# A change to a kernel

A Trainium2 kernel in Tile for eight cores. Each change is traced through the code before it is run; then its result is given, and at the end why.

## The inputs

From the reference program:

~~~python
kernel_name = 'mk_prb_d1_jaxref_r2_17cfbd'
~~~

The reference program's inputs, by name, type and shape, before any split over the cores:

~~~text
L0_attn_x: bfloat16 [4, 2048, 512]
L0_attn_wq: bfloat16 [512, 512]
L0_attn_wk: bfloat16 [512, 512]
L0_attn_wv: bfloat16 [512, 512]
L0_attn_wo: bfloat16 [512, 512]
L0_ffn_Wq: bfloat16 [512, 512]
L0_ffn_bq: bfloat16 [512]
L0_ffn_Wk: bfloat16 [512, 512]
L0_ffn_bk: bfloat16 [512]
L0_ffn_Wv: bfloat16 [512, 512]
L0_ffn_bv: bfloat16 [512]
L0_ffn_Wp: bfloat16 [512, 512]
L0_ffn_bp: bfloat16 [512]
L0_ffn_Wr: bfloat16 [15, 512]
L0_ffn_br: bfloat16 [15]
L0_ffn_Ws: bfloat16 [2, 512]
L0_ffn_bs: bfloat16 [2]
L0_ffn_temperature: bfloat16 [16, 1, 1]
L0_ffn_query_embedding: bfloat16 [16, 1, 32]
~~~

## The kernel

This version passes the check below. Lines that stand in the diff are not repeated here, as marked.

~~~python
import math
from collections import deque
import numpy as np
import concourse.bass as bass
import concourse.tile as tile
from concourse import mybir
F32 = mybir.dt.float32
BF = mybir.dt.bfloat16
AF = mybir.ActivationFunctionType
OP = mybir.AluOpType
AX = mybir.AxisListType
D = 512
NH = 16
HD = 32
CH = ("core_a", "core_b")
T = 1024
TK = 2048
NT = T // 128
NKT = TK // 128
EPS_ATT = 1e-6
EPS_LN = 1e-5
def BC(ap, axis, n):
    shape = list(ap.shape)
    shape[axis] = n
    return ap.broadcast_to(shape)
def input_shard_spec():
    return {"L0_attn_x": (CH, None, None)}
def kernel(tc, ins, outs):
    nc = tc.nc
    out = outs[0]
    x = ins["L0_attn_x"]
    groups = [list(range(8))]
    pe, dve, act, pool, sp = nc.tensor, nc.vector, nc.scalar, nc.gpsimd, nc.sync
    import contextlib
    es = contextlib.ExitStack()
    with es:
        def sb(name, bufs=1):
            return es.enter_context(tc.sbuf_pool(name=name, bufs=bufs))
        const = sb("const")
        big = sb("big")
        ps_s = es.enter_context(tc.psum_pool(name="ps_s", bufs=2))
        ps_a = es.enter_context(tc.psum_pool(name="ps_a", bufs=1))
        ps_o = es.enter_context(tc.psum_pool(name="ps_o", bufs=1))
# ... lines 44 to 95 stand in the diff
        pool.affine_select(out=ident[:], in_=ident[:], pattern=[[-1, 128]], base=0, channel_multiplier=1,
                           compare_op=OP.is_equal, fill=0.0)
        caus = const.tile([128, 128], BF, name="caus")
        pool.memset(caus[:], 1.0)
        pool.affine_select(out=caus[:], in_=caus[:], pattern=[[1, 128]], base=0, channel_multiplier=-1,
                           compare_op=OP.is_ge, fill=0.0)
        bmask = const.tile([128, 4, 33], BF, name="bmask")
# ... lines 103 to 126 stand in the diff
        vl = big.tile([128, NT, NH, 33], BF, name="vl")
        pool.memset(vl[:, :, :, 32:33], 1.0)
        hn = big.tile([128, NT, D], BF, name="hn")
        rden = big.tile([128, NH, NT], F32, name="rden")
        rr = big.tile([128, NT, D], BF, name="rr")
        WT = {}
        WpT = big.tile([128, 4, D], BF, name="WpT")
        wrsT = const.tile([128, 4, 17], BF, name="wrsT")
        mv = const.tile([128, 16, 2], F32, name="mv")
        rst = const.tile([128, 16], F32, name="rst")
# ... lines 137 to 147 stand in the diff
            if head_mode[0]:
                rot[0] = (rot[0] + 1) % 4
                if rot[0] < 2:
                    return ps_s.tile(shape, dt, name="S", tag="S")
                if rot[0] == 2:
                    return ps_a.tile(shape, dt, name="A", tag="A")
            return ps_o.tile(shape, dt, name="O", tag="O")
        evac_i = [0]
        def copy(out, in_):
            evac_i[0] += 1
            if head_mode[0] and evac_i[0] % 2:
                act.copy(out=out, in_=in_)
            else:
                dve.tensor_copy(out=out, in_=in_)
        def ln_stats(src, t):
            st = wk4.tile([128, 6], F32, name="bst")
            dve.bn_stats(out=st[:], in_=src)
            dve.bn_aggr(out=mv[:, t, :], in_=st[:])
# ... lines 166 to 175 stand in the diff
            for c in range(4):
                pe.transpose(p[:, c, :], xn[:, c * 128:(c + 1) * 128], ident[:])
            copy(xnT[:, :, t * 128:(t + 1) * 128], p[:])
# ... lines 179 to 185 stand in the diff
                WT[k] = wk2.tile([128, 4, 128], BF, name="t" + k)
                copy(WT[k][:], p[:])
        def wrs_T():
            p = psum_o([128, 4, 18], BF)
            for c in range(4):
# ... lines 191 to 211 stand in the diff
                for c in range(4):
                    pe.matmul(p[:, tt, :, :], lhsT=xnT[:, c, (4 * n + tt) * 128:(4 * n + tt + 1) * 128],
# ... lines 214 to 272 stand in the diff
        S, P = {}, {}
        acc = {}
# ... lines 275 to 286 stand in the diff
            P[i] = pp.tile([128, 3, 512], BF, name="P")
            act.activation(out=P[i][:, 0:n, :], in_=S[i][:, 0:n, :], func=AF.Exp)
        fin_q = []
# ... lines 290 to 302 stand in the diff
                    dve.reciprocal(out=rden[:, h, t0:t0 + nq], in_=a[:, :, 32])
                    dve.tensor_tensor(out=hn[:, t0:t0 + nq, h * 32:(h + 1) * 32], in0=a[:, :, 0:32],
                                      in1=BC(rden[:, h, t0:t0 + nq].rearrange("p (t o) -> p t o", o=1), 2, 32),
                                      op=OP.mult)
                    if blocks[bid][3] is not None:
                        fin_q.append(blocks[bid][3])
        lqT, lkT, qbd, kna = {}, {}, {}, {}
        Sbd = {}
        stot = big.tile([128, 4, 132], BF, name="stot")
        later = deque()
        qbds = [big.tile([128, 2, 4, 128], BF, name=f"qbd{i}") for i in range(4)]
        for i in range(4):
            pool.memset(qbds[i][:], 0.0)
        def lp_round(which, g, n):
            if which == "wq":
                lqT[g, n] = plq.tile([128, 512], BF, name="lq")
                d = lqT[g, n][:]
            else:
                if n == 0:
                    lkT[g] = big.tile([128, T], BF, name=f"lk{g}")
                d = lkT[g][:, n * 512:(n + 1) * 512]
            p = psum_o([128, 512], F32)
            for c in range(4):
                pe.matmul(p[:], lhsT=wat[which][:, c, g * 128:(g + 1) * 128], rhs=xnT[:, c, n * 512:(n + 1) * 512],
                          start=(c == 0), stop=(c == 3))
            xs = wk2.tile([128, 512], BF, name="lxs")
            dve.tensor_copy(out=xs[:], in_=p[:])
            def fin():
                e = wk2.tile([128, 512], BF, name="lxe")
                act.activation(out=e[:], in_=xs[:], func=AF.Exp)
                pool.tensor_scalar(out=e[:], in0=e[:], scalar1=1.0, scalar2=None, op0=OP.min)
                dve.scalar_tensor_tensor(out=d, in0=xs[:], scalar=1.0, in1=e[:], op0=OP.add, op1=OP.max)
            later.append(fin)
        def lv_round(t):
            p = psum_o([128, 512], F32)
            for c in range(4):
                pe.matmul(p[:], lhsT=xnT[:, c, t * 128:(t + 1) * 128], rhs=wat["wv"][:, c, :],
                          start=(c == 0), stop=(c == 3))
            dve.tensor_copy(out=vl[:, t, :, 0:32], in_=p[:].rearrange("p (h d) -> p h d", d=32))
        def flush():
            while later:
                later.popleft()()
        def kn_round(g):
            flush()
            p = psum_o([128, 8, 128], BF)
            for t in range(8):
                pe.transpose(p[:, t, :], lkT[g][:, t * 128:(t + 1) * 128], ident[:])
            kna[g] = wk1.tile([128, 8, 128], BF, name="kna")
            dve.tensor_copy(out=kna[g][:], in_=p[:])
        srun = {}
        def delta_round(g, cs):
            p = psum_o([128, len(cs), 132], F32)
            if cs[0] == 0:
                Sbd[g] = big.tile([128, NT, 132], BF, name=f"Sbd{g}")
            for i, c in enumerate(cs):
                pe.matmul(p[:, i, :], lhsT=kna[g][:, c, :], rhs=vl[:, c, 4 * g:4 * g + 4, :], start=True, stop=True)
            for i, c in enumerate(cs):
                nxt = wk4.tile([128, 132], F32, name="srun")
                if c == 0:
                    dve.tensor_tensor(out=nxt[:], in0=p[:, i, :], in1=bmask[:].rearrange("p h e -> p (h e)"), op=OP.mult)
                else:
                    dve.tensor_tensor(out=nxt[:], in0=p[:, i, :], in1=srun[g][:], op=OP.add)
                srun[g] = nxt
                dst = Sbd[g][:, c + 1, :] if c < NT - 1 else stot[:, g, :]
                pool.tensor_tensor(out=dst, in0=nxt[:], in1=bmask[:].rearrange("p h e -> p (h e)"), op=OP.mult)
        base = big.tile([128, 4, 132], BF, name="base")
        g2 = big.tile([128, 2, 528], BF, name="g2")
# ... lines 370 to 376 stand in the diff
                                                     remote_sem=cc.sems[0], repeat="R p f -> S p R f")
                cc.wait_inc(cc.sems[0], inc, acquire=[gath[:]])
        def base_load():
            slot = (pid // 2) * 2
            sp.dma_start(out=g2[:, 1, :], in_=gbox[0][:, bass.ds(slot, 1), :].rearrange("p o f -> p (o f)"))
            sp.dma_start(out=base[:].rearrange("p g e -> p (g e)"),
                         in_=g2[:, bass.ds(half, 1), :].rearrange("p o f -> p (o f)"))
        AT = {}
        linn = {}
        def qbd_load(g, c):
            flush()
            qbd[g] = qbds[g]
            for h in range(4):
                sp.dma_start(out=qbd[g][32 * h:32 * h + 32, :, h, :],
                             in_=lqT[g, c // 4][32 * h:32 * h + 32, (c % 4) * 128:(c % 4 + 2) * 128]
                             .rearrange("p (c t) -> p c t", c=2))
        def a_round(g, c):
            p = psum_o([128, 4, 128], F32)
            pe.matmul(p[:], lhsT=lkT[g][:, c * 128:(c + 1) * 128], rhs=qbd[g][:, c % 2, :, :], start=True, stop=True)
            AT[g, c] = wk4.tile([128, 4, 128], BF, name="AT")
            dve.tensor_tensor(out=AT[g, c][:], in0=p[:],
                              in1=BC(caus[:].rearrange("p (o t) -> p o t", o=1), 1, 4), op=OP.mult)
        def o_round(g, cs):
            p = psum_o([128, len(cs), 4, 33], F32)
            for i, c in enumerate(cs):
                q = lqT[g, c // 4][:, (c % 4) * 128:(c % 4 + 1) * 128]
                pe.matmul(p[:, i, :, :], lhsT=q, rhs=base[:, g, :], start=True, stop=False, skip_group_check=True)
                if c > 0:
                    pe.matmul(p[:, i, :, :], lhsT=q, rhs=Sbd[g][:, c, :], start=False, stop=False, skip_group_check=True)
                for h in range(4):
                    pe.matmul(p[:, i, h, :], lhsT=AT[g, c][:, h, :], rhs=vl[:, c, 4 * g + h, :],
                              start=False, stop=True, skip_group_check=True)
            n = len(cs)
            d = wk2.tile([128, n, 4], F32, name="lden")
            dve.tensor_scalar(out=d[:], in0=p[:, :, :, 32], scalar1=EPS_ATT, scalar2=None, op0=OP.add)
            dve.reciprocal(out=d[:], in_=d[:])
            if g == 0:
                linn[cs[0]] = wk2.tile([128, 2, D], BF, name="linn")
            dve.tensor_tensor(out=linn[cs[0]][:, :, g * 128:(g + 1) * 128].rearrange("p c (h d) -> p c h d", d=32),
                              in0=p[:, :, :, 0:32],
                              in1=BC(d[:].rearrange("p c (h o) -> p c h o", o=1), 3, 32), op=OP.mult)
        def toT(src, t, name):
            p = psum_o([128, 2, 4, 128], BF)
            for i in range(2):
                for c in range(4):
                    pe.transpose(p[:, i, c, :], src[:, i, c * 128:(c + 1) * 128], ident[:])
            d = wk2.tile([128, 2, 4, 128], BF, name=name)
            dve.tensor_copy(out=d[:], in_=p[:])
            return d
        lT = {}
        def linT_round(t):
            lT[t] = toT(linn[t], t, "hT")
        def wo_round(t):
            d = lT[t - t % 2]
            p = psum_o([128, 512], F32)
            for c in range(4):
                pe.matmul(p[:], lhsT=d[:, t % 2, c, :], rhs=wat["wo"][:, c, :], start=(c == 0), stop=(c == 3))
            b = wk1.tile([128, D], F32, name="xbp", tag="sq")
            xt = load_x(own0 + t * 128)
            pool.tensor_tensor(out=b[:], in0=xt[:], in1=bpb[:], op=OP.add)
            dve.tensor_tensor(out=rr[:, t, :], in0=p[:], in1=b[:], op=OP.add)
        hT = {}
        every_n = [0]
        def finish(q0, ql):
            items = []
            t0, n = q0 // 128, ql // 128
            G = wk2.tile([128, 4], F32, name="G")
            hts = {}
            def tr(t):
                hts[t] = toT(hn[:, t:t + 2, :], t, "hT")
                hts[t + 1] = hts[t]
            def logits():
                p = psum_o([128, n, 17], F32)
                for i in range(n):
                    t = t0 + i
                    for c in range(4):
                        pe.matmul(p[:, i, :], lhsT=hts[t][:, t % 2, c, :], rhs=wrsT[:, c, :], start=(c == 0), stop=(c == 3))
                l = wk2.tile([128, n, 17], F32, name="lg")
                dve.tensor_tensor(out=l[:], in0=p[:], in1=BC(b17[:].rearrange("p (o e) -> p o e", o=1), 1, n), op=OP.add)
                m = wk2.tile([128, n, 2], F32, name="lm")
                dve.tensor_reduce(out=m[:, :, 0], in_=l[:, :, 0:2], axis=AX.X, op=OP.max)
                dve.tensor_reduce(out=m[:, :, 1], in_=l[:, :, 2:17], axis=AX.X, op=OP.max)
                dve.tensor_tensor(out=l[:, :, 0:2], in0=l[:, :, 0:2], in1=BC(m[:, :, 0:1], 2, 2), op=OP.subtract)
                dve.tensor_tensor(out=l[:, :, 2:17], in0=l[:, :, 2:17], in1=BC(m[:, :, 1:2], 2, 15), op=OP.subtract)
                e = wk2.tile([128, n, 17], F32, name="le")
                act.activation(out=e[:], in_=l[:], func=AF.Exp)
                z = wk2.tile([128, n, 4], F32, name="lz")
                t8 = wk2.tile([128, n, 8], F32, name="t8")
                for i in range(n):
                    dve.max(out=t8[:, i, :], in_=e[:, i, 2:17])
                dve.tensor_reduce(out=z[:, :, 0], in_=e[:, :, 0:2], axis=AX.X, op=OP.add)
                dve.tensor_reduce(out=z[:, :, 1], in_=e[:, :, 2:17], axis=AX.X, op=OP.add)
                dve.tensor_reduce(out=z[:, :, 2], in_=t8[:, :, 0:3], axis=AX.X, op=OP.add)
                dve.reciprocal(out=z[:, :, 0:2], in_=z[:, :, 0:2])
                sw = wk2.tile([128, n, 2], F32, name="sw")
                dve.tensor_tensor(out=sw[:], in0=e[:, :, 0:2], in1=BC(z[:, :, 0:1], 2, 2), op=OP.mult)
                u = wk2.tile([128, n, 2], F32, name="lu")
                dve.tensor_tensor(out=u[:, :, 0], in0=sw[:, :, 0], in1=sw[:, :, 1], op=OP.add)
                dve.scalar_tensor_tensor(out=u[:, :, 1], in0=z[:, :, 2], scalar=3.0, in1=z[:, :, 1], op0=OP.mult, op1=OP.mult)
                dve.tensor_tensor(out=u[:], in0=u[:], in1=sw[:], op=OP.mult)
                dve.tensor_reduce(out=G[:, 0:n], in_=u[:], axis=AX.X, op=OP.add)
                dve.tensor_scalar(out=G[:, 0:n], in0=G[:, 0:n], scalar1=2.0, scalar2=None, op0=OP.mult)
            mine = wk2.tile([128, 2, D], BF, name="mine")
            def wp(t):
                p = psum_o([128, 512], F32)
                for c in range(4):
                    pe.matmul(p[:], lhsT=hts[t][:, t % 2, c, :], rhs=WpT[:, c, :], start=(c == 0), stop=(c == 3))
# ... lines 484 to 490 stand in the diff
                        remote_sem=cc.sems[0], repeat="R p f -> S p R f")
                    cc.wait_inc(cc.sems[0], inc, acquire=[ev[:]])
                o = out.rearrange("b s f -> (b s) f").rearrange("(r t p) f -> p r t f", r=8, p=128)
                for r in range(8):
                    sp.dma_start(out=o[:, r, t0:t0 + n, :], in_=ev[:, r, :, :])
            for t in range(t0, t0 + n, 2):
                items.append(lambda t=t: tr(t))
            items.append(logits)
            for t in range(t0, t0 + n):
# ... lines 500 to 537 stand in the diff
        def pre(f, *fs):
            def run():
                for q in fs:
# ... lines 541 to 562 stand in the diff
            lin.append(ld(lv_round, t))
        for gg in range(4):
            for n in range(2):
                lin.append(ld(lp_round, "wk", gg, n))
            lin.append(None)
            lin.append(ld(kn_round, gg))
            for cs in ([0, 1, 2], [3, 4, 5], [6, 7]):
                lin.append(ld(delta_round, gg, cs))
        lin.append(pre(xchg, ld(load_wat, "wq"), ld(load_wat, "wo")))
        for n in range(2):
            for g in range(4):
                lin.append(ld(lp_round, "wq", g, n))
            if n == 0:
                lin.append(base_load)
            lin.append(None)
            for c in range(4 * n, 4 * n + 4, 2):
                for g in range(4):
                    lin.append(pre(ld(a_round, g, c), *([ld(qbd_load, gg, c) for gg in range(4)] if g == 0 else [])))
                    lin.append(ld(a_round, g, c + 1))
                    lin.append(ld(o_round, g, [c, c + 1]))
# ... lines 583 to 598 stand in the diff
            if i + 1 < ns:
                emit_qk(i + 1)
            if i > 0:
                emit_pv(i - 1)
            while fin_q:
                q0, ql = fin_q.pop(0)
                for a in range(q0, q0 + ql, 256):
                    bg.extend(finish(a, 256))
            nfin = 30 if i < 140 else 0
            left = len(bg) + len(pq) + nfin
# ... lines 609 to 614 stand in the diff
                    it = bg.popleft()
                if it is not None:
                    it()
        emit_pv(ns - 1)
        while fin_q:
            q0, ql = fin_q.pop(0)
            for a in range(q0, q0 + ql, 256):
                bg.extend(finish(a, 256))
        while later:
            later.popleft()()
        head_mode[0] = True
        while bg:
            it = bg.popleft()
            if it is not None:
                it()
~~~

## The check

Each version is built for the chip and then run in the instruction-level simulator with its race detector on. The run must end, and the outputs must be finite and agree with the reference within bounds. A version can fail by a data race, a semaphore race, a deadlock, NaN or inf, wrong values, a read of memory that it has not written, or a refusal by the build. The simulator fills memory that was never written with NaN and refuses most reads of bytes that still belong to an earlier tile. Tile gives a tile its slot at its first write; tiles of one tag take their slots in the order in which the code first writes them, while other ready work may be reordered; a deadlock over slots is found when the kernel is built.

## Change 1, to the kernel above

~~~diff
--- before.py
+++ after.py
@@ -44,52 +44,53 @@
         es.enter_context(tc.manual_schedule())
         pid = sp.partition_id()
         half = pid % 2
-        px = sb("px", 6)
-        pwn = sb("pwn", 4)
+        px = sb("px", 2)
+        ov = sb("ov")
+        KB = 1024
+        xq = [ov.tile([128, 4, D], BF, name=f"xq{i}", offset=(12 + 4 * i) * KB) for i in range(4)]
         own0 = half * T
         oth0 = T - half * T
-        wn = {}
-        def load_w(k, g, eng):
-            wn[k, g] = pwn.tile([128, D], BF, name="wn")
-            eng.dma_start(out=wn[k, g][:], in_=ins["L0_ffn_" + k][g * 128:(g + 1) * 128, :])
+        wn = {k: ov.tile([128, 4, D], BF, name="n" + k, offset=4 * i * KB) for i, k in enumerate(("Wk", "Wq", "Wv"))}
+        def load_w(k, eng, g0=0, g1=4):
+            eng.dma_start(out=wn[k][:, g0:g1, :],
+                          in_=ins["L0_ffn_" + k][g0 * 128:g1 * 128, :].rearrange("(g p) n -> p g n", p=128))
         def load_x(row):
             xt = px.tile([128, D], BF, name="xt")
             sp.dma_start(out=xt[:], in_=x[0, bass.ds(row, 128), :])
             return xt
-        for k in ("Wk", "Wq", "Wv"):
-            load_w(k, 0, act)
-        xts = {}
-        for t in range(6):
-            xts[t] = load_x(own0 + t * 128)
-        def bcast(name, src, n):
+        def bcast(name, src, n, eng):
             t = const.tile([128, n], BF, name=name)
-            act.dma_start(out=t[:], in_=bass_bcast(src, n))
+            eng.dma_start(out=t[:], in_=bass_bcast(src, n))
             return t
         def bass_bcast(src, n):
             return BC(src.rearrange("(o n) -> o n", o=1), 0, 128)
-        bqb = bcast("bqb", ins["L0_ffn_bq"][:], D)
-        bvb = bcast("bvb", ins["L0_ffn_bv"][:], D)
-        bpb = bcast("bpb", ins["L0_ffn_bp"][:], D)
+        for t in range(4):
+            sp.dma_start(out=xq[0][:, t, :], in_=x[0, bass.ds(own0 + t * 128, 128), :])
+        tmpb = bcast("tmpb", ins["L0_ffn_temperature"][:, 0, 0], NH, act)
+        for k in ("Wq", "Wk", "Wv"):
+            load_w(k, act, 0, 1)
+        qe = const.tile([NH, HD], BF, name="qe")
+        act.dma_start(out=qe[:], in_=ins["L0_ffn_query_embedding"][:, 0, :])
+        bqb = bcast("bqb", ins["L0_ffn_bq"][:], D, act)
+        for i in range(1, 4):
+            row = own0 + i * 512 if i < 2 else oth0 + (i - 2) * 512
+            sp.dma_start(out=xq[i][:], in_=x[0, bass.ds(row, 512), :].rearrange("(t p) n -> p t n", p=128))
+        bvb = bcast("bvb", ins["L0_ffn_bv"][:], D, sp)
+        for k in ("Wq", "Wk", "Wv"):
+            load_w(k, sp, 1, 4)
+        bpb = bcast("bpb", ins["L0_ffn_bp"][:], D, sp)
         b17 = const.tile([128, 17], BF, name="b17")
-        act.dma_start(out=b17[:, 0:2], in_=bass_bcast(ins["L0_ffn_bs"][:], 2))
-        act.dma_start(out=b17[:, 2:17], in_=bass_bcast(ins["L0_ffn_br"][:], 15))
-        tmpb = const.tile([128, NH], BF, name="tmpb")
-        act.dma_start(out=tmpb[:], in_=bass_bcast(ins["L0_ffn_temperature"][:, 0, 0], NH))
-        qet = const.tile([128, 4], BF, name="qet")
-        act.dma_start(out=qet[:], in_=ins["L0_ffn_query_embedding"][:, 0, :].rearrange("(g h) d -> (h d) g", g=4))
-        tpt = const.tile([128, 4], BF, name="tpt")
-        for h in range(4):
-            act.dma_start(
-                out=tpt[h * 32:(h + 1) * 32, :],
-                in_=BC(ins["L0_ffn_temperature"][:, 0, 0].rearrange("(g h o) -> h o g", g=4, o=1)[h], 0, 32))
+        sp.dma_start(out=b17[:, 0:2], in_=bass_bcast(ins["L0_ffn_bs"][:], 2))
+        sp.dma_start(out=b17[:, 2:17], in_=bass_bcast(ins["L0_ffn_br"][:], 15))
+        wrs = const.tile([17, D], BF, name="wrs")
+        sp.dma_start(out=wrs[0:2, :], in_=ins["L0_ffn_Ws"][:, :])
+        sp.dma_start(out=wrs[2:17, :], in_=ins["L0_ffn_Wr"][:, :])
+        xts = {t: xq[t // 4][:, t % 4, :] for t in range(16)}
         wat = {}
         paw = sb("paw", 2)
         def load_wat(k):
             wat[k] = paw.tile([128, 4, D], BF, name="aw")
             sp.dma_start(out=wat[k][:], in_=ins["L0_attn_" + k].rearrange("(c p) n -> p c n", p=128))
-        wrs = const.tile([17, D], BF, name="wrs")
-        act.dma_start(out=wrs[0:2, :], in_=ins["L0_ffn_Ws"][:, :])
-        act.dma_start(out=wrs[2:17, :], in_=ins["L0_ffn_Wr"][:, :])
         ident_np = np.eye(128, dtype=np.float32)
         ident = const.tile([128, 128], BF, name="ident")
         pool.memset(ident[:], 1.0)
@@ -103,24 +104,33 @@
         pool.memset(bmask[:], 0.0)
         for h in range(4):
             pool.memset(bmask[h * 32:(h + 1) * 32, h, :], 1.0)
+        xw = const.tile([128, 512], BF, name="xw")
+        pool.memset(xw[:], 0.0)
         mhalf = const.tile([128, 32], F32, name="mhalf")
         pool.memset(mhalf[:], -0.5)
-        def softplus(src, n, name):
-            a = const.tile([128, n], F32, name=name + "a")
-            e = const.tile([128, n], F32, name=name + "e")
-            r = const.tile([128, n], F32, name=name + "r")
-            dve.tensor_scalar(out=a[:], in0=src, scalar1=-1.0, scalar2=None, op0=OP.mult)
-            dve.tensor_tensor(out=a[:], in0=a[:], in1=src, op=OP.min)
+        epsb = const.tile([128, 2], F32, name="epsb")
+        pool.memset(epsb[:, 0:1], EPS_LN)
+        pool.memset(epsb[:, 1:2], 0.0)
+        spr = const.tile([128, NH], F32, name="spr")
+        qer = const.tile([128, NH], F32, name="qer")
+        def softplus():
+            a = const.tile([128, NH], F32, name="spa")
+            e = const.tile([128, NH], F32, name="spe")
+            pool.tensor_scalar(out=a[:], in0=tmpb[:], scalar1=0.0, scalar2=2.0, op0=OP.min, op1=OP.mult)
+            pool.tensor_tensor(out=a[:], in0=a[:], in1=tmpb[:], op=OP.subtract)
             act.activation(out=e[:], in_=a[:], func=AF.Exp)
-            dve.tensor_scalar(out=e[:], in0=e[:], scalar1=1.0, scalar2=None, op0=OP.add)
+            pool.tensor_scalar(out=e[:], in0=e[:], scalar1=1.0, scalar2=None, op0=OP.add)
             act.activation(out=e[:], in_=e[:], func=AF.Ln)
-            dve.scalar_tensor_tensor(out=r[:], in0=src, scalar=0.0, in1=e[:], op0=OP.max, op1=OP.add)
-            dve.tensor_scalar(out=r[:], in0=r[:], scalar1=1.0 / math.sqrt(HD), scalar2=None, op0=OP.mult)
-            return r
-        spb = softplus(tmpb[:], NH, "spb")
-        spt = softplus(tpt[:], 4, "spt")
-        qesp = const.tile([128, 4], F32, name="qesp")
-        dve.tensor_tensor(out=qesp[:], in0=qet[:], in1=spt[:], op=OP.mult)
+            act.activation(out=a[:, 0:1], in_=epsb[:, 1:2], func=AF.Sqrt)
+            pool.tensor_scalar(out=spr[:], in0=tmpb[:], scalar1=0.0, scalar2=None, op0=OP.max)
+            pool.tensor_tensor(out=spr[:], in0=spr[:], in1=e[:], op=OP.add)
+            pool.tensor_scalar(out=spr[:], in0=spr[:], scalar1=1.0 / math.sqrt(HD), scalar2=None, op0=OP.mult)
+        def rep4(ap):
+            return BC(ap.rearrange("p (o d) -> p o d", o=1), 1, 4)
+        def qe_T():
+            p = psum_o([128, NH], BF)
+            pe.transpose(p[:], rep4(qe[:]), ident[0:NH, 0:NH])
+            dve.tensor_tensor(out=qer[:], in0=p[:], in1=spr[:], op=OP.mult)
         xnT = big.tile([128, 4, TK], BF, name="xnT")
         V = big.tile([128, NKT, NH, 33], BF, name="V")
         pool.memset(V[:, :, :, 32:33], 1.0)
@@ -137,11 +147,10 @@
         wk1 = sb("wk1", 1)
         wk2 = sb("wk2", 2)
         wk4 = sb("wk4", 4)
-        pkr = sb("pkr", 8)
+        pkr = sb("pkr", 2)
         pqr = sb("pqr", 4)
         plq = sb("plq", 5)
         pp = sb("pp", 3)
-        evp = sb("evp", 1)
         head_mode = [True]
         rot = [0]
         def psum_o(shape, dt):
@@ -166,10 +175,20 @@
         def ln_rstd(t0, n):
             pool.tensor_scalar(out=rst[:, t0:t0 + n], in0=mv[:, t0:t0 + n, 1], scalar1=EPS_LN, scalar2=None, op0=OP.add)
             pool.tensor_tensor(out=rst[:, t0:t0 + n], in0=rst[:, t0:t0 + n], in1=mhalf[:, 0:n], op=OP.pow)
-        def ln_norm(src, t):
-            xn = wk4.tile([128, D], BF, name="xn")
-            dve.tensor_scalar(out=xn[:], in0=src, scalar1=mv[:, t, 0:1], scalar2=rst[:, t:t + 1],
-                              op0=OP.subtract, op1=OP.mult)
+        def ln_rstd_act(t0, n):
+            act.activation(out=rst[:, t0:t0 + n], in_=mv[:, t0:t0 + n, 1], func=AF.Sqrt, bias=epsb[:, 0:1])
+            dve.reciprocal(out=rst[:, t0:t0 + n], in_=rst[:, t0:t0 + n])
+        nmr = const.tile([128, 16], F32, name="nmr")
+        def ln_nmr(t0, n):
+            pool.tensor_tensor(out=nmr[:, t0:t0 + n], in0=mv[:, t0:t0 + n, 0], in1=rst[:, t0:t0 + n], op=OP.mult)
+            pool.tensor_scalar(out=nmr[:, t0:t0 + n], in0=nmr[:, t0:t0 + n], scalar1=-1.0, scalar2=None, op0=OP.mult)
+        def ln_norm(t, eng="dve"):
+            xn = wk2.tile([128, D], BF, name="xn")
+            if eng == "act":
+                act.activation(out=xn[:], in_=xts[t], func=AF.Identity, scale=rst[:, t:t + 1], bias=nmr[:, t:t + 1])
+            else:
+                dve.tensor_scalar(out=xn[:], in0=xts[t], scalar1=mv[:, t, 0:1], scalar2=rst[:, t:t + 1],
+                                  op0=OP.subtract, op1=OP.mult)
             return xn
         def ln_T(xn, t):
             p = psum_o([128, 4, 128], BF)
@@ -179,7 +198,7 @@
         def w_T(k, g):
             p = psum_o([128, 4, 128], BF)
             for c in range(4):
-                pe.transpose(p[:, c, :], wn[k, g][:, c * 128:(c + 1) * 128], ident[:])
+                pe.transpose(p[:, c, :], wn[k][:, g, c * 128:(c + 1) * 128], ident[:])
             if k == "Wp":
                 copy(WpT[:, :, g * 128:(g + 1) * 128], p[:])
             else:
@@ -191,21 +210,28 @@
                 pe.transpose(p[:, c, 0:17], wrs[:, c * 128:(c + 1) * 128], ident[0:17, 0:17])
             dve.tensor_copy(out=wrsT[:], in_=p[:, :, 0:17])
         KR, QR = {}, {}
-        KT, QT, qn = {}, {}, {}
-        def k_round(g, n):
-            p = psum_o([128, 512], F32)
+        qn = {}
+        def k_part(n):
+            if n == 0:
+                KR[0] = pkr.tile([128, 4, 512], BF, name="KR")
+            p = psum_o([128, 4, 128], F32)
+            for h in range(4):
+                for c in range(4):
+                    for r in range(4):
+                        pe.matmul(p[32 * r:32 * r + 32, h, :], lhsT=WT["Wk"][:, c, 32 * h:32 * h + 32],
+                                  rhs=xnT[:, c, (4 * n + r) * 128:(4 * n + r + 1) * 128],
+                                  start=(c == 0), stop=(c == 3))
+            copy(KR[0][:, :, n * 128:(n + 1) * 128], p[:])
+        def k_round(g, h):
+            if h == 0:
+                KR[g] = pkr.tile([128, 4, 512], BF, name="KR")
+            p = psum_o([128, 4, 128], F32)
             for c in range(4):
-                pe.matmul(p[:], lhsT=WT["Wk"][:, c, :],
-                          rhs=xnT[:, c, n * 512:(n + 1) * 512], start=(c == 0), stop=(c == 3))
-            kt = wk2.tile([128, 512], BF, name="KT")
-            copy(kt[:], p[:])
-            for h in range(4):
-                hh = g * 4 + h
-                if n == 0:
-                    KR[hh] = pkr.tile([128, 512], BF, name="KR")
                 for r in range(4):
-                    sp.dma_start(out=KR[hh][32 * r:32 * r + 32, n * 128:(n + 1) * 128],
-                                 in_=kt[32 * h:32 * h + 32, r * 128:(r + 1) * 128])
+                    pe.matmul(p[32 * r:32 * r + 32, :, :], lhsT=WT["Wk"][:, c, 32 * h:32 * h + 32],
+                              rhs=xnT[:, c, :].rearrange("p (j r s) -> p r j s", r=4, s=128)[:, r],
+                              start=(c == 0), stop=(c == 3))
+            copy(KR[g][:, h, :], p[:].rearrange("p j s -> p (j s)"))
         def v_round(g, n):
             p = psum_o([128, 4, 4, 32], F32)
             for tt in range(4):
@@ -214,59 +240,68 @@
                               rhs=WT["Wv"][:, c, :], start=(c == 0), stop=(c == 3))
             dve.tensor_tensor(out=V[:, 4 * n:4 * n + 4, 4 * g:4 * g + 4, 0:32], in0=p[:],
                               in1=BC(bvb[:, g * 128:(g + 1) * 128].rearrange("p (o h d) -> p o h d", o=1, d=32), 1, 4), op=OP.add)
-        def q_round(g, n):
+        def q_round(g, n, fast=False):
             p = psum_o([128, 4, 128], F32)
             for tt in range(4):
                 for c in range(4):
                     pe.matmul(p[:, tt, :], lhsT=xnT[:, c, (4 * n + tt) * 128:(4 * n + tt + 1) * 128],
                               rhs=WT["Wq"][:, c, :], start=(c == 0), stop=(c == 3))
+            e = dve if fast else pool
             qf = wk1.tile([128, 16, 32], F32, name="qf")
             dve.tensor_tensor(out=qf[:].rearrange("p (t h) d -> p t (h d)", t=4), in0=p[:],
                               in1=BC(bqb[:, g * 128:(g + 1) * 128].rearrange("p (o n) -> p o n", o=1), 1, 4),
                               op=OP.add)
             sq = wk1.tile([128, 16, 32], F32, name="sq")
-            pool.tensor_tensor(out=sq[:], in0=qf[:], in1=qf[:], op=OP.mult)
+            e.tensor_tensor(out=sq[:], in0=qf[:], in1=qf[:], op=OP.mult)
             ss = wk2.tile([128, 16], F32, name="ss")
             dve.tensor_reduce(out=ss[:], in_=sq[:], axis=AX.X, op=OP.add)
-            pool.tensor_tensor(out=ss[:], in0=ss[:], in1=mhalf[:, 0:16], op=OP.pow)
+            if fast:
+                act.activation(out=ss[:], in_=ss[:], func=AF.Sqrt, bias=epsb[:, 1:2])
+                dve.reciprocal(out=ss[:], in_=ss[:])
+            else:
+                pool.tensor_tensor(out=ss[:], in0=ss[:], in1=mhalf[:, 0:16], op=OP.pow)
             f = wk2.tile([128, 4, 4], F32, name="qfac")
-            pool.tensor_tensor(out=f[:], in0=ss[:].rearrange("p (t h) -> p t h", t=4),
-                               in1=BC(spb[:, 4 * g:4 * g + 4].rearrange("p (o h) -> p o h", o=1), 1, 4), op=OP.mult)
+            e.tensor_tensor(out=f[:], in0=ss[:].rearrange("p (t h) -> p t h", t=4),
+                            in1=BC(spr[:, 4 * g:4 * g + 4].rearrange("p (o h) -> p o h", o=1), 1, 4), op=OP.mult)
             if n == 0:
                 qn[g] = wk1.tile([128, 8, 128], BF, name="qn")
-            pool.tensor_tensor(out=qn[g][:, 4 * n:4 * n + 4, :].rearrange("p t (h d) -> p (t h) d", d=32), in0=qf[:],
-                               in1=BC(f[:].rearrange("p t (h o) -> p (t h) o", o=1), 2, 32), op=OP.mult)
-        def qT_round(g):
-            p = psum_o([128, 8, 128], BF)
-            for t in range(8):
-                pe.transpose(p[:, t, :], qn[g][:, t, :], ident[:])
-            QT[g] = wk2.tile([128, T], BF, name="QT")
-            dve.tensor_scalar(out=QT[g][:].rearrange("p (t n) -> p t n", t=8), in0=p[:],
-                              scalar1=qesp[:, g:g + 1], scalar2=None, op0=OP.add)
-        def q_rep(hh):
+            e.tensor_tensor(out=qn[g][:, 4 * n:4 * n + 4, :].rearrange("p t (h d) -> p (t h) d", d=32), in0=qf[:],
+                            in1=BC(f[:].rearrange("p t (h o) -> p (t h) o", o=1), 2, 32), op=OP.mult)
+        def qr_round(hh, t0=0, n=8):
             g, h = hh // 4, hh % 4
-            QR[hh] = pqr.tile([128, T], BF, name="QR")
-            for r in range(4):
-                sp.dma_start(out=QR[hh][32 * r:32 * r + 32, :], in_=QT[g][32 * h:32 * h + 32, :])
+            p = psum_o([128, n, 128], BF)
+            for t in range(n):
+                pe.transpose(p[:, t, :], rep4(qn[g][:, t0 + t, 32 * h:32 * h + 32]), ident[:])
+            if t0 == 0:
+                QR[hh] = pqr.tile([128, T], BF, name="QR")
+            d = QR[hh][:, t0 * 128:(t0 + n) * 128].rearrange("p (t n) -> p t n", t=n)
+            if head_mode[0] and hh == 1:
+                act.activation(out=d, in_=p[:], func=AF.Identity, bias=qer[:, hh:hh + 1])
+            else:
+                dve.tensor_scalar(out=d, in0=p[:], scalar1=qer[:, hh:hh + 1], scalar2=None, op0=OP.add)
         banks = []
         blocks = []
-        QBL = [[(0, 512), (512, 512)]] * 3 + [[(0, 512), (512, 256), (768, 256)]]
-        order = []
-        for g in range(3):
-            for h in range(4 * g, 4 * g + 4):
-                for qb in QBL[g]:
-                    order.append((h, qb, None))
-        for qb in QBL[3]:
+        def block(h, q0, ql, fin, acc_of=None, a0=0):
+            blocks.append((h, q0, ql, fin, acc_of, a0))
+            return len(blocks) - 1
+        def tiles(ql, js):
+            per = 512 // ql
+            return [[4 * (j + i) + r for i in range(per)] for j in range(js[0], js[1], per) for r in range(4)]
+        ids = [block(h, 0, 512, None, 0, 4 * h) for h in range(3)]
+        for j in range(4):
+            for h in range(3):
+                for kts in tiles(512, (j, j + 1)):
+                    banks.append((ids[h], h, 0, 512, kts, kts[0] == 0, kts[0] == 15))
+        order = [(3, (0, 512), None)] + [(h, (512, 512), None) for h in range(4)]
+        for h in range(4, 12):
+            for qb in ((0, 512), (512, 512)):
+                order.append((h, qb, None))
+        for qb in ((0, 512), (512, 256), (768, 256)):
             for h in range(12, 16):
                 order.append((h, qb, qb if h == 15 else None))
         for (h, (q0, ql), fin) in order:
-            per = 512 // ql
-            lst = []
-            for j in range(0, 4, per):
-                for r in range(4):
-                    lst.append([4 * (j + i) + r for i in range(per)])
-            bid = len(blocks)
-            blocks.append((h, q0, ql, fin))
+            bid = block(h, q0, ql, fin)
+            lst = tiles(ql, (0, 4))
             for i, kts in enumerate(lst):
                 banks.append((bid, h, q0, ql, kts, i == 0, i == len(lst) - 1))
         steps = [banks[i:i + 3] for i in range(0, len(banks), 3)]
@@ -275,12 +310,10 @@
         def emit_qk(i):
             S[i] = ps_s.tile([128, 3, 512], F32, name="S", tag="S")
             for s, (bid, h, q0, ql, kts, first, last) in enumerate(steps[i]):
-                if first and h + 2 < NH and h + 2 not in QR:
-                    q_rep(h + 2)
                 for m, kt in enumerate(kts):
                     r, j = kt % 4, kt // 4
                     pe.matmul(S[i][:, s, m * ql:(m + 1) * ql],
-                              lhsT=KR[h][32 * r:32 * r + 32, j * 128:(j + 1) * 128],
+                              lhsT=KR[h // 4][32 * r:32 * r + 32, h % 4, j * 128:(j + 1) * 128],
                               rhs=QR[h][32 * r:32 * r + 32, q0:q0 + ql], start=True, stop=True)
         def emit_exp(i):
             n = len(steps[i])
@@ -290,13 +323,20 @@
         def emit_pv(i):
             for s, (bid, h, q0, ql, kts, first, last) in enumerate(steps[i]):
                 nq = ql // 128
+                acc_of, a0 = blocks[bid][4:6]
                 if first:
-                    acc[bid] = ps_a.tile([128, nq, 33], F32, name="A", tag="A")
-                a = acc[bid]
+                    if acc_of is None:
+                        acc[bid] = ps_a.tile([128, nq, 33], F32, name="A", tag="A")
+                    elif acc_of == bid:
+                        acc[bid] = ps_a.tile([128, 12, 33], F32, name="A", tag="A")
+                    else:
+                        acc[bid] = acc[acc_of]
+                a = acc[bid][:, a0:a0 + nq, :]
+                opens = acc_of is None or acc_of == bid
                 for m, kt in enumerate(kts):
                     for qt in range(nq):
                         pe.matmul(a[:, qt, :], lhsT=P[i][:, s, m * ql + qt * 128:m * ql + (qt + 1) * 128],
-                                  rhs=V[:, kt, h, :], start=(first and m == 0 and qt == 0),
+                                  rhs=V[:, kt, h, :], start=(opens and first and m == 0 and qt == 0),
                                   stop=(last and m == len(kts) - 1), skip_group_check=True)
                 if last:
                     t0 = q0 // 128
@@ -370,7 +410,7 @@
         pool.memset(g2[:, 0, :], 0.0)
         gbox = []
         def xchg():
-            gath = evp.tile([128, 8, 528], BF, name="every", tag="every")
+            gath = ov.tile([128, 8, 528], BF, name="gath", offset=12 * KB)
             gbox.append(gath)
             with tc.collective(replica_groups=groups, shared_outs=[gath[:]], sems=1) as cc:
                 inc = cc.remote_dma_broadcast_einops(gath[:], stot[:].rearrange("p g e -> p (g e)"),
@@ -484,7 +524,7 @@
                 dve.scalar_tensor_tensor(out=mine[:, t - t0, :], in0=p[:], scalar=G[:, t - t0:t - t0 + 1],
                                          in1=rr[:, t, :], op0=OP.mult, op1=OP.add)
             def send():
-                ev = evp.tile([128, 8, n, D], BF, name="every", tag="every")
+                ev = ov.tile([128, 8, n, D], BF, name="every", offset=0)
                 with tc.collective(replica_groups=groups, shared_outs=[ev[:]], sems=1) as cc:
                     inc = cc.remote_dma_broadcast_einops(
                         ev[:].rearrange("p r t f -> p r (t f)"), mine[:, 0:n, :].rearrange("p t f -> p (t f)"),
@@ -500,38 +540,51 @@
                 items.append(lambda t=t: wp(t))
             items.append(send)
             return items
-        for k in ("Wk", "Wq", "Wv"):
+        def ln_T_group(ts, eng="dve"):
+            prev = None
+            for t in ts:
+                xn = ln_norm(t, eng)
+                if prev is not None:
+                    ln_T(prev, t - 1)
+                prev = xn
+            ln_T(prev, ts[-1])
+        warm = ps_o.tile([128, 512], F32, name="O", tag="O")
+        for i in range(14):
+            pe.matmul(warm[:], lhsT=ident[:], rhs=xw[:], start=True, stop=True)
+        softplus()
+        for k in ("Wq", "Wk", "Wv"):
             w_T(k, 0)
-        nload = [6]
-        def ln_group(ts):
-            for t in ts:
-                ln_stats(xts[t][:], t)
-            ln_rstd(ts[0], len(ts))
-            xns = [ln_norm(xts[t][:], t) for t in ts]
-            for t in ts:
-                m = nload[0]
-                if m < 16:
-                    xts[m] = load_x(own0 + m * 128 if m < 8 else oth0 + (m - 8) * 128)
-                    nload[0] += 1
-            for t, xn in zip(ts, xns):
-                ln_T(xn, t)
-        for t in range(0, 8, 4):
-            ln_group(range(t, t + 4))
-            n = t // 4
-            q_round(0, n)
-            k_round(0, n)
-            v_round(0, n)
-        qT_round(0)
-        q_rep(0)
-        q_rep(1)
-        for t in range(8, 16, 4):
-            ln_group(range(t, t + 4))
-            n = t // 4
-            k_round(0, n)
-            v_round(0, n)
-        for k in ("Wq", "Wk", "Wv"):
-            load_w(k, 1, sp)
+        qe_T()
+        for t in range(4):
+            ln_stats(xts[t], t)
+        ln_rstd_act(0, 4)
+        ln_T_group(range(4))
+        for t in range(4, 6):
+            ln_stats(xts[t], t)
+        q_round(0, 0, True)
+        act.activation(out=nmr[:, 15:16], in_=epsb[:, 1:2], func=AF.Exp)
+        k_part(0)
+        for t in range(6, 8):
+            ln_stats(xts[t], t)
+        ln_rstd(4, 4)
+        ln_nmr(4, 4)
+        for h in range(3):
+            qr_round(h, 0, 4)
+        v_round(0, 0)
+        ln_T_group(range(4, 8), "act")
         head_mode[0] = False
+        early = {0: [], 1: [], 2: []}
+        for n in (1, 2, 3):
+            ts = list(range(4 * n, 4 * n + 4))
+            e = early[n - 1]
+            if n > 1:
+                for t in ts:
+                    e.append(lambda t=t: ln_stats(xts[t], t))
+                e.append(lambda ts=ts: ln_rstd(ts[0], 4))
+                for t in ts:
+                    e.append(lambda t=t: ln_T(ln_norm(t), t))
+            e.append(lambda n=n: k_part(n))
+            e.append(lambda n=n: v_round(0, n))
         bg = deque()
         def ld(f, *a):
             return lambda: f(*a)
@@ -541,22 +594,30 @@
                     q()
                 f()
             return run
-        proj, lin = {}, []
+        first_use, last_use = {}, {}
+        for i, st in enumerate(steps):
+            for b in st:
+                first_use.setdefault(b[1], i)
+                last_use[b[1]] = i
+        pq = deque()
+        pq.append((12, ld(qr_round, 3, 0, 4)))
+        pq.append((12, ld(q_round, 0, 1)))
+        for h in range(4):
+            pq.append((13, ld(qr_round, h, 4, 4)))
         for g in range(1, 4):
-            a = proj[g] = []
+            m = last_use[4 * g - 5] + 2 if g > 1 else 20
             for k in ("Wq", "Wk", "Wv"):
-                nx = [ld(load_w, k, g + 1, sp)] if g < 3 else [ld(load_w, "Wp", ("Wq", "Wk", "Wv").index(k), sp)]
-                if g == 3 and k == "Wv":
-                    nx.append(ld(load_w, "Wp", 3, sp))
-                a.append(pre(ld(w_T, k, g), *nx))
+                pq.append((m, ld(w_T, k, g)))
             for n in range(2):
-                a.append(ld(q_round, g, n))
-            a.append(ld(k_round, g, 0))
-            a.append(ld(qT_round, g))
-            for n in range(1, 4):
-                a.append(ld(k_round, g, n))
+                pq.append((m, ld(q_round, g, n)))
+            pq.append((m, ld(k_round, g, 0)))
             for n in range(4):
-                a.append(ld(v_round, g, n))
+                pq.append((m, ld(v_round, g, n)))
+            pq.append((last_use[4 * g - 4] + 2, ld(qr_round, 4 * g)))
+            for h in range(1, 4):
+                pq.append((m, ld(k_round, g, h)))
+                pq.append((last_use[4 * g - 4 + h] + 2, ld(qr_round, 4 * g + h)))
+        lin = []
         load_wat("wv")
         load_wat("wk")
         for t in range(NT):
@@ -583,16 +644,18 @@
                 lin.append(ld(linT_round, c))
                 lin.append(ld(wo_round, c))
                 lin.append(ld(wo_round, c + 1))
-        tailw = [wrs_T] + [ld(w_T, "Wp", g) for g in range(4)]
-        pq = deque()
-        for g in range(1, 4):
-            pq.extend((43 * (g - 1) + 2, f) for f in proj[g])
+        def wp_load():
+            wn["Wp"] = ov.tile([128, 4, D], BF, name="nWp", offset=24 * KB + 256)
+            load_w("Wp", sp)
+        tailw = [pre(wrs_T, wp_load)] + [ld(w_T, "Wp", g) for g in range(4)]
         bg.extend(lin)
         pq.extend((0, f) for f in tailw)
         ns = len(steps)
-        print("steps", ns, "bg", len(bg))
         emit_qk(0)
         for i in range(ns):
+            if i % 4 == 3 and i // 4 in early:
+                for f in early[i // 4]:
+                    f()
             emit_exp(i)
             if later:
                 later.popleft()()
@@ -609,6 +672,8 @@
             k = 1 if left <= ns - i else 2
             for _ in range(k):
                 it = None
+                if i < 12:
+                    break
                 if pq and pq[0][0] <= i:
                     it = pq.popleft()[1]
                 elif bg:
~~~

### Trace

1. Hunks in order.
 - Loads: `px` goes to 2, `pwn` goes, pool `ov` gets fixed offsets: `wn` at 0/4/8 KiB, `xq0..3` at 12/16/20/24 KiB; DMAs are regrouped on act and sp.
 - Constants: `xw`, `epsb`, `spr`, `qer`; softplus rewritten; `qe_T` added.
 - Pools: `pkr` 8 to 2, `evp` gone.
 - LN: an ACT variant with `nmr`; `xn` moves to `wk2`.
 - `k_part`/`k_round` write `KR` through column tiles; `qr_round` makes replicated QT by transposes; KT/QT DMAs go.
 - Banks: heads 0 to 2 are interleaved over j, sharing one `A` tile.
 - `gath`, `every` and `nWp` sit in `ov` at 12 KiB, 0 and 24.25 KiB.
 - Schedule: `early`, `pq` gates, `i < 12` break.

2. Do the `ov` aliases ever overlap live data? In bytes: `wn` 0 to 12288, `xq` 12288 to 28672, `gath` 12288+8448=20736, `every` 8·2·512·2=16384 from 0, `nWp` 24832 to 28928. `xq` is last read by `ln_norm(15)`, emitted at i=11. `xchg` is in `bg`, untouched before i=12. The last `w_T(k,3)` precedes `wp_load` in the FIFO `pq`, and `every` first comes after the first `fin`. `gath` is read by `base_load`, which precedes every `finish` item in `bg`. Program order is therefore right for each alias, and Tile orders the later tile's first write behind the earlier tile's accesses. The remote writes go through `shared_outs`, as the old shared `every` tag did.

3. Space: 28.25 KiB comes in for `ov`; out go 4 (`px`), 4 (`pwn`), 16 (`evp`), 2 (KT), 4 (QT), 2 (`xn`). `pkr` stays 8 KiB. `xw` adds 1 KiB, the rest is small. Growth is about nil.

4. Softplus: `min(t,0)*2 - t` is -|t|; then ln(1+exp(-|t|)) plus max(t,0), scaled. `tmpb` is broadcast to 128 partitions, so `spr[:,h]` is the head's scale everywhere. `epsb` is memset before the Sqrt that reads it. Pool touches only SBUF here. The Sqrt into `a[:,0:1]` follows Exp's read on the same engine and its result has no reader.

5. `qe_T`: `rep4(qe)` is [16,4,32], so the output is [128,16] with row 32r+d, column h; the identity is 16×16. `qer` = qe·spr per partition. `qr_round` input [128,4,32] gives 128 rows, four copies of 32 dims, plus bias `qer[:,hh]`. That equals the old `qT_round` plus four DMAs. The outputs are BF with even unit-step runs.

6. Does `k_part` break accumulation? For each h, c is outer and r inner, with `start=(c==0)` on `p[32r:32r+32,h,:]`. Four groups are open together, in four quadrants of one bank. The Trainium skill's PSUM page says `first_mm` clears bits over the bank in the written quadrants only, and that groups in different quadrants are independent. h=1 starts after h=0 has finished; only bits are cleared, not data. All use full 128 rows, so these are column tiles, not different row tiles. `KR[0][32r.., h, n*128]` holds tile 4n+r, matching the reader's `r, j = kt%4, kt//4`. `k_round` gives the same layout through "(j r s) -> p r j s".

7. Shared accumulator: ids 0, 1, 2 have `acc_of=0` and `a0` 0, 4, 8; [128,12,33] F32 is 1584 bytes, one bank. Only block 0's first matmul has start, and bank order j=0, h=0, r=0 puts it first. It clears the bank's bits in all quadrants, so heads 1 and 2 overwrite first and then add. At j=3, head 0 is read by VectorE while heads 1 and 2 still have matmuls in that bank. Could that collide? Same-tile, same-bank accesses by two engines are serialized by Tile, and the PSUM page permits a synchronised mid-group read. Reading head 0's columns is complete at kts[0]==15.

8. Early steps: 48 banks make steps 0 to 15, four per j. `early[0]` runs at i=3 before `emit_qk(4)`; `early[1]` at 7 before step 8; `early[2]` at 11 before step 12. xnT tiles 4 to 7 come from the head; 8 to 11 and 12 to 15 are made inside the lists before their `k_part`. `v_round(0,1)` precedes `emit_pv(4)` at i=5. All use `O`, since `head_mode` is off.

9. `pq` deadlines at the slow rate of one per step: i=12 `qr_round(3,0,4)`, 13 `q_round(0,1)`, 14 to 17 second halves of QR. Head 3 begins at bank 48, step 16, emitted at i=15: ready. Head 0's second half begins at bank 64, step 21. Group 1 starts at 20: ten items end at 29, then `qr_round(4)` at 30; head 4 starts at bank 128, step 42, emitted at 41. Head 3 ends in step 42, so QR[7] waits to 44, needed at bank 224, step 74. Group 2 starts at 44, needed at step 85; group 3 at 87, needed at step 128. QR[15] passes at 129 and is needed at bank 432, step 144.

10. Slots: `QR` has 4; QR[4] replaces QR[0] at last_use+2, after its reads are emitted. `KR` has 2; KR[2] comes at 44, after head 3's last step 42, and KR[3] at 87 after head 7's step 85. `qn` has one slot: `q_round(g,0)` follows all `qr_round` of g-1 in the FIFO. `xn` with 2: in `ln_T_group`, xn2's writer follows `ln_T(xn0)`. No writer waits on a reader emitted later.

11. LN: `xts[t]` maps to own rows for 0 to 7, other rows for 8 to 15. `ln_nmr(4,4)` precedes the ACT normalisation, which gives x·rst − mean·rst. The Exp into `nmr[:,15:16]` touches a column nobody reads. `warm` reads `ident` and the memset `xw` and is never read, so its slot is free for the next `O`.

12. Weights: part g=0 on act and 1 to 3 on sp write disjoint slices, each read under `wn[k][:, g]`. `wp_load` runs before `w_T("Wp",g)`, since its item `pre(wrs_T, wp_load)` stands ahead of them in the FIFO `pq`.

13. Row tiles in `emit_qk`: for ql=256, kts of one bank share r, so no two row tiles share a bank in one fill.

14. No fault was found. The riskiest new access is the remote write of `gath` and `every` over `xq` and `wn`; the `i < 12` break plus FIFO order closes it. A smaller remainder is how the builder treats fixed offsets and the broadcast transpose operand; of the latter the Trainium skill does not say. The forecast is a pass.

Verdict before the run: it passes the check (chance of passing: 77 in 100).

### Result

The version was refused by the build.

~~~text
AssertionError: matmul: the stationary operand (lhsT) lowers to [[32, 16], [0, 4], [1, 32]], which must be a [K, M] pattern with exactly one free dimension (got 3 dims including the partition dim); slice or rearrange lhsT so its free dims merge (the compiler back end: "RHS AP can only have one free dimension")
~~~

## Trying a fix

The build refuses a stationary operand with three dims, [[32, 16], [0, 4], [1, 32]]. That is `rep4(qe[:])` in `qe_T`: 16 partitions of row 32, four copies at step 0, then 32 elements. `pe.transpose` passes its input as lhsT, and the [0, 4] and [1, 32] dims cannot merge into one free dimension. `qr_round` passes `rep4(qn[g][...])` with the same two free dims, so it would be refused next. The change's `rep4` line, which returns a broadcast view, is the fault. The four copies have to exist in SBUF as 128 consecutive elements before the transpose. A VectorE copy can read the broadcast view. Its output can share the `sq` slot: 8*128 BF elements are 2048 bytes, as are 16*32 F32, so no space is added.

~~~diff
--- before.py
+++ after.py
@@ -127,8 +127,13 @@
             pool.tensor_scalar(out=spr[:], in0=spr[:], scalar1=1.0 / math.sqrt(HD), scalar2=None, op0=OP.mult)
         def rep4(ap):
-            return BC(ap.rearrange("p (o d) -> p o d", o=1), 1, 4)
+            k, n = ap.shape[0], ap.shape[1]
+            r4 = wk1.tile([128, n, 128], BF, name="rep4", tag="sq")
+            dve.tensor_copy(out=r4[0:k, :, :].rearrange("p n (o d) -> p n o d", o=4),
+                            in_=BC(ap.rearrange("p n (o d) -> p n o d", o=1), 2, 4))
+            return r4
         def qe_T():
+            q4 = rep4(qe[:].rearrange("p (n d) -> p n d", n=1))
             p = psum_o([128, NH], BF)
-            pe.transpose(p[:], rep4(qe[:]), ident[0:NH, 0:NH])
+            pe.transpose(p[:], q4[0:NH, 0, :], ident[0:NH, 0:NH])
             dve.tensor_tensor(out=qer[:], in0=p[:], in1=spr[:], op=OP.mult)
         xnT = big.tile([128, 4, TK], BF, name="xnT")
@@ -270,7 +275,8 @@
         def qr_round(hh, t0=0, n=8):
             g, h = hh // 4, hh % 4
+            q4 = rep4(qn[g][:, t0:t0 + n, 32 * h:32 * h + 32])
             p = psum_o([128, n, 128], BF)
             for t in range(n):
-                pe.transpose(p[:, t, :], rep4(qn[g][:, t0 + t, 32 * h:32 * h + 32]), ident[:])
+                pe.transpose(p[:, t, :], q4[:, t, :], ident[:])
             if t0 == 0:
                 QR[hh] = pqr.tile([128, T], BF, name="QR")
~~~

Both transposes now take a stationary operand of 128 consecutive elements per partition, and the values and their order stay the same. The `sq` slot gains users, but each waits only for readers emitted earlier, so no cycle over slots should arise. The remaining risk is a second fault hidden by the early refusal: the column-tiled `k_part` and `k_round`, the fixed offsets under `gath` and `every`, or total SBUF space. That risk is moderate. Chance of passing: 70 in 100.

The patched version passed the check.

The run confirms the patch, though not on a chip. It cures the fault: both transposes read materialised copies. "The four copies have to exist in SBUF" is false. Four transposes of the plain source into `p[32 * r:32 * r + 32, ...]`, the column placement of `k_part`, are another place to mend. The added VectorE copies share the single `sq` slot with `q_round` and `wo_round`.

## Why change 1 failed

The rule comes from the message: without DoubleRow, a stationary operand must lower to a `[K, M]` pattern with exactly one free dimension. A count of four at step 0 before a run of 32 can never merge into one.

Before the change no such view reached a transpose. `qT_round` passed `qn[g][:, t, :]`, one run of 128 columns, and `q_rep` made the four copies afterwards by DMA.

On a chip. The build refuses this version, so no program exists and nothing reaches a chip.

The trace in hindsight. Step 5 went wrong. It computed the logical shape [16,4,32] and the resulting rows, and closed on the values. It assumed that a stationary operand may have two free dimensions, one of step 0. Apart from the two `rep4` calls, every printed lhsT or transpose source is one run of columns, and in the patched version those two are as well.

Step 14 did name the broadcast transpose operand as open, but called it "a smaller remainder" and forecast a pass.

Step 8 holds. The loop runs `early` at the top of iteration i, before `emit_qk(i + 1)`, and `emit_pv(i - 1)` follows, so `emit_pv(4)` at i=5 is right. Step 9's count of ten items from 20 to 29 holds: three `w_T`, two `q_round`, one `k_round`, four `v_round`. The 44 and 87 of steps 9 and 10 are only gates: at one item per step `qr_round(7)` takes i=44, so group 2 starts at 45 and KR[2] comes at 50, and likewise group 3 starts at 88 and KR[3] comes at 93, all still in time.

Where a change feeds a broadcast or rearranged view to a matmul or transpose as the stationary operand, outside `perf_mode=DoubleRow` with its 3D pattern, write its [step, count] list and check that everything after the partition dimension merges into one dimension, since the builder refuses more.
